# A change to a kernel

A Trainium2 kernel in raw Bass. Each change is traced through the code before it is run; then its result is given, and at the end why.

## The inputs

From the reference program:

~~~python
kernel_name = 'mk_prb_d1_jaxref_r4_178fbd'
_drawn_inputs = setup_inputs
def setup_inputs(seed: int=0):
    np.random.seed(seed)
    _w = jnp.asarray
    def _L0_attn_setup():
        import jax, jax.numpy as jnp
        import numpy as np
        B, T, DM = (4, 512, 256)
        H, DK, DV = (16, 64, 64)
        key = jax.random.key(seed)
        ks = jax.random.split(key, 6)
        s = 0.02
        x = jax.random.normal(ks[0], (B, T, DM), dtype=jnp.float32)
        Wq = jax.random.normal(ks[1], (H, DM, DK), dtype=jnp.float32) * s
        Wk = jax.random.normal(ks[2], (H, DM, DK), dtype=jnp.float32) * s
        Wv = jax.random.normal(ks[3], (H, DM, DV), dtype=jnp.float32) * s
        Wo = jax.random.normal(ks[4], (H * DV, DM), dtype=jnp.float32) * s
        bo = jnp.zeros((DM,), dtype=jnp.float32)
        return {'x': x, 'Wq': Wq, 'Wk': Wk, 'Wv': Wv, 'Wo': Wo, 'bo': bo}
    _L0_attn_in = _L0_attn_setup()
    def _L0_ffn_setup():
        import jax, jax.numpy as jnp
        import numpy as np
        B, S, D = (2, 512, 256)
        I = 128
        E = 16
        TOP_K = 2
        def _mlp(x, wg, wu, wd):
            return jnp.einsum('bsi,id->bsd', jax.nn.silu(x @ wg) * (x @ wu), wd)
        key = jax.random.key(seed)
        ks = jax.random.split(key, 10)
        sc_d = 1.0 / np.sqrt(D)
        sc_i = 1.0 / np.sqrt(I)
        return {'x': jax.random.normal(ks[0], (B, S, D), dtype=jnp.float32), 'gate_w': jax.random.normal(ks[1], (D, E), dtype=jnp.float32) * sc_d, 'gate_b': jnp.zeros((E,), dtype=jnp.float32), 'shared_wg': jax.random.normal(ks[2], (D, I), dtype=jnp.float32) * sc_d, 'shared_wu': jax.random.normal(ks[3], (D, I), dtype=jnp.float32) * sc_d, 'shared_wd': jax.random.normal(ks[4], (I, D), dtype=jnp.float32) * sc_i, 'experts_wg': jax.random.normal(ks[5], (E, D, I), dtype=jnp.float32) * sc_d, 'experts_wu': jax.random.normal(ks[6], (E, D, I), dtype=jnp.float32) * sc_d, 'experts_wd': jax.random.normal(ks[7], (E, I, D), dtype=jnp.float32) * sc_i}
    _L0_ffn_in = _L0_ffn_setup()
    _d = {'L0_attn_x': _L0_attn_in['x'], 'L0_attn_Wq': _L0_attn_in['Wq'], 'L0_attn_Wk': _L0_attn_in['Wk'], 'L0_attn_Wv': _L0_attn_in['Wv'], 'L0_attn_Wo': _L0_attn_in['Wo'], 'L0_attn_bo': _L0_attn_in['bo'], 'L0_ffn_gate_w': _L0_ffn_in['gate_w'], 'L0_ffn_gate_b': _L0_ffn_in['gate_b'], 'L0_ffn_shared_wg': _L0_ffn_in['shared_wg'], 'L0_ffn_shared_wu': _L0_ffn_in['shared_wu'], 'L0_ffn_shared_wd': _L0_ffn_in['shared_wd'], 'L0_ffn_experts_wg': _L0_ffn_in['experts_wg'], 'L0_ffn_experts_wu': _L0_ffn_in['experts_wu'], 'L0_ffn_experts_wd': _L0_ffn_in['experts_wd']}
    _x0 = _d['L0_attn_x']
    _d['L0_attn_x'] = jax.random.normal(jax.random.fold_in(jax.random.key(seed), 1), (16, 512, 256), dtype=_x0.dtype)
    del _x0
    return _d
def setup_inputs(seed=0):
    import zlib
    import numpy as np
    out = dict(_drawn_inputs(seed))
    spreads = {'L0_attn_bo': (0.0, 0.379), 'L0_ffn_gate_b': (0.0, 0.1)}
    factors = {'L0_attn_Wq': 8.0, 'L0_attn_Wk': 8.0, 'L0_attn_Wv': 5.061, 'L0_attn_Wo': 5.084}
    for name, (base, spread) in spreads.items():
        noise = np.random.default_rng([zlib.crc32(name.encode()), seed]).standard_normal(out[name].shape)
        drawn = base * np.exp(spread * noise) if base else spread * noise
        out[name] = jnp.asarray(drawn.astype(out[name].dtype))
    for name, factor in factors.items():
        out[name] = (out[name] * factor).astype(out[name].dtype)
    return out
~~~

## The kernel

This version passes the check below. Parts that the changes do not touch are left out, as marked.

~~~python
from contextlib import ExitStack
import numpy as np
import concourse.bass as bass
from concourse import mybir
F32 = mybir.dt.float32
F32R = mybir.dt.float32r
BF16 = mybir.dt.bfloat16
I32 = mybir.dt.int32
ALU = mybir.AluOpType
ACT = mybir.ActivationFunctionType
AX = mybir.AxisListType
P = 128
B, T, D = 16, 512, 256
H, DK = 16, 64
E, FF = 16, 128
KD = D // P
QT = T // P
NTOK = B * T
TT = NTOK // P
PAIRS = H // 2
HALVES = 2
HI, LO = 0, 1
SCALE = DK ** -0.5
EPS = 1e-5
MASKED = -1e30
SLOT_TILE = 256
SUB = SLOT_TILE // P
SLOT_TILES = 2 * NTOK // SLOT_TILE + E
SLOTS = SLOT_TILES * SLOT_TILE
WPART = KD * FF
WROW = 3 * WPART
PASSES = ((HI, HI), (LO, HI), (HI, LO))
START = 1
DMA = 16
def gate_cols(k):
    return slice(k * FF, (k + 1) * FF)
def up_cols(k):
    return slice(WPART + k * FF, WPART + (k + 1) * FF)
DOWN_COLS = slice(2 * WPART, 3 * WPART)
def wait_apart(eng, semaphore, value, begun):
    value = eng.to_reg(value)
    eng.wait_ge(begun, 1)
    eng.wait_ge(semaphore, value)
def stage_a(nc, ins, dram, keep):
    begun = keep["begun"]
    with ExitStack() as ctx:
        def sb(name, shape, dt=F32):
            return ctx.enter_context(nc.sbuf_tensor("a_" + name, shape, dt))
        def pb(name, shape, dt=F32):
            return ctx.enter_context(nc.psum_tensor("a_" + name, shape, dt))
        def sem(name):
            return ctx.enter_context(nc.semaphore("a_" + name))
# ... lines 53 to 78 left out
        before = sb("before", [P, P], BF16)
# ... lines 80 to 126 left out
        ZERO_PARTS = SLOTS * D // (P * 2048)
# ... lines 128 to 146 left out
        with nc.Block() as block:
# ... lines 148 to 185 left out
            def _(pool):
                for counter in (xn_done, xt_ready, lg_out, lt_out, *xnt_stored, *xn_stored, lo_done):
                    pool.sem_inc(counter, START)
                pool.memset(begun_at[:, :], 0.0).then_inc(begun, 1)
                pool.memset(gate_w[:, :, :], 0.0).then_inc(made, 1)
                pool.memset(zeros[:, :], 0.0).then_inc(zeroed, 1)
                pool.memset(eps[:, :], EPS).then_inc(made, 1)
                pool.memset(ones[:, :], 1.0).then_inc(made, 1)
                pool.memset(ones_b[:, :], 1.0).then_inc(made, 1)
                pool.memset(before[:, :], 1.0).then_inc(made, 1)
                pool.memset(ident[:, :], 0.0).then_inc(made, 1)
                pool.memset(keep["mask"][:, :], 0.0).then_inc(made, 1)
                pool.wait_ge(made, 7)
                pool.affine_select(out=before[:, :], in_=before[:, :], compare_op=ALU.is_gt, fill=0.0, base=0,
                                   pattern=[[1, P]], channel_multiplier=-1).then_inc(made, 1)
                pool.affine_select(out=ident[:, :], in_=ident[:, :], compare_op=ALU.not_equal, fill=1.0, base=0,
                                   pattern=[[-1, P]], channel_multiplier=1).then_inc(made, 1)
                pool.affine_select(out=keep["mask"][:, T - P:T], in_=keep["mask"][:, T - P:T], compare_op=ALU.is_ge,
                                   fill=MASKED, base=0, pattern=[[-1, P]], channel_multiplier=1).then_inc(made, 1)
                pool.iota(rank_i[:, :], pattern=[[-1, E]], base=E, channel_multiplier=0).then_inc(made, 1)
                pool.iota(tile_i[:, :], pattern=[[SLOT_TILE, SLOT_TILES]], base=0, channel_multiplier=0).then_inc(made, 1)
                pool.iota(row_i[:, :], pattern=[[0, 1]], base=0, channel_multiplier=1).then_inc(made, 1)
                for n, (_, view, parts) in enumerate(loads):
                    pool.wait_ge(stage_hi, n + 1)
                    src = view if len(parts[HI].shape) == 3 else view.rearrange("p (j h) d -> p j h d", h=2)
                    pool.tensor_tensor(parts[LO], src, parts[HI].bitcast(F32), ALU.subtract).then_inc(stage_used, 1)
                pool.wait_ge(shared_hi, 1)
                pool.tensor_tensor(shared[:, LO, :], shared_in[:, :], shared[:, HI, :].bitcast(F32), ALU.subtract
                                   ).then_inc(shared_split, 1)
# ... lines 215 to 272 left out
                def normalise(b, loads, r, free):
                    dve.wait_ge(std_done, b + 1)
                    dve.reciprocal(rstd[r][:, :], std[r][:, :]).then_inc(rstd_done, 1)
                    dve.wait_ge(rstd_done, b + 1)
                    dve.wait_ge(xn_stored[r], START + (loads - 1) * DMA)
                    if free is not None:
                        dve.wait_ge(xt_ready, free)
                    for q in range(QT):
                        last = dve.tensor_scalar(xn[r][:, q, :], x_in[r][:, q, :], mean_var[r][:, q, 0:1],
                                                 rstd[r][:, q:q + 1], ALU.subtract, ALU.mult)
                    last.then_inc(xn_done, 1)
# ... lines 284 to 364 left out
            def _(pe):
                pe.wait_ge(made, MADE)
                pe.wait_ge(gw_split, 1)
                with pe.Fori(0, B // 2) as g:
                    for r in range(2):
                        b = g * 2 + r
# ... lines 371 to 393 left out
                for n in range(2):
                    pe.matmul(xt_ps[0][:, n, :], before[:, :], flat[:, n * T:(n + 1) * T], start=True, stop=True)
                    last = pe.matmul(xt_ps[1][:, n, :], ones_b[:, :], flat[:, n * T:(n + 1) * T], start=True, stop=True)
                last.then_inc(rank_ready, 1)
MADE = 13
def stage_b(nc, ins, dram, keep):
    begun = keep["begun"]
    with ExitStack() as ctx:
        def sb(name, shape, dt=F32):
            return ctx.enter_context(nc.sbuf_tensor("b_" + name, shape, dt))
        def pb(name, shape, dt=F32):
            return ctx.enter_context(nc.psum_tensor("b_" + name, shape, dt))
        def sem(name):
            return ctx.enter_context(nc.semaphore("b_" + name))
        DEEP = 4
# ... lines 409 to 435 left out
        SCATTERS = 2 * QT
        def batches(eng, step):
            with eng.Fori(0, B // DEEP - 1) as g:
                for r in range(DEEP):
                    step(g * DEEP + r, g, r, lambda a: True)
            for r in range(DEEP):
                step(B - DEEP + r, B // DEEP - 1, r, lambda a, r=r: r + a < DEEP)
        def round_of(g, r, ahead):
            return g + (r + ahead) // DEEP
        with nc.Block() as block:
            @block.sync
            def _(sp):
# ... lines 448 to 453 left out
                def pack(expert):
                    for n, name in enumerate(("wg", "wu", "wd")):
                        to = dram["experts"][bass.ds(expert, 2), :, n * WPART:(n + 1) * WPART]
                        src = ins["L0_ffn_experts_" + name][bass.ds(expert, 2), :, :]
                        for k in range(KD if n < 2 else 1):
                            part = (to[:, :, k * FF:(k + 1) * FF], src[:, k * P:(k + 1) * P, :]) if n < 2 else (to, src)
                            sp.dma_start(*part).then_inc(packed, DMA)
                def step(b, g, r, there):
# ... lines 462 to 484 left out
            def _(pool):
                for counter in (gu_ready, hidden_done, base_done, y_ready, *base_stored, xt_done):
                    pool.sem_inc(counter, START)
                with pool.Fori(0, B // DEEP) as g:
                    for r in range(DEEP):
                        wait_apart(pool, rows_loaded[r], (g + 1) * DMA, begun)
                        wait_apart(pool, placed, (g * DEEP + r + 1) * 2, begun)
                        for q in range(QT):
                            for n in range(2):
                                pool.indirect_dma_start(
                                    out=dram["queued"][:, :],
                                    out_offset=bass.IndirectOffsetOnAxis(ap=place[r][:, n, q:q + 1], axis=0),
                                    in_=rows[r][:, q, :], in_offset=None,
                                    bounds_check=SLOTS - 1, oob_is_err=False).then_inc(queued[r], DMA)
                for r in range(DEEP):
                    pool.wait_ge(queued[r], B // DEEP * SCATTERS * DMA)
            @block.tensor
            def _(pe):
                def transposes(b, g, r):
                    pe.wait_ge(rows_loaded[r], (g + 1) * DMA)
                    pe.wait_ge(xt_done, START + b * KD)
                    for k in range(KD):
                        for q in range(QT):
                            last = pe.transpose(xt_ps[:, k, q * P:(q + 1) * P], rows[r][:, q, k * P:(k + 1) * P],
                                                ident[:, :])
                        last.then_inc(xt_ready, 1)
                def step(b, g, r, there):
                    pe.wait_ge(xt_done, START + (b + 1) * KD)
                    pe.wait_ge(hidden_done, START + b)
                    for to, cols in ((gate_ps[r % 2], gate_cols), (up_ps[r % 2], up_cols)):
                        n = 0
                        for k in range(KD):
                            for wa, xb in PASSES:
                                n += 1
                                last = pe.matmul(to[:, :], w[:, wa, cols(k)], xt[r % 2][:, xb, k, :], start=(n == 1),
                                                 stop=(n == KD * len(PASSES)))
                    last.then_inc(gu_ready, 1)
                    if there(1):
                        transposes(b + 1, round_of(g, r, 1), (r + 1) % DEEP)
                    pe.wait_ge(hs_done, b + 1)
                    pe.wait_ge(base_done, START + b)
                    for q in range(QT):
                        for n, (ha, wb) in enumerate(PASSES):
                            last = pe.matmul(y_ps[:, q, :], hs[r % 2][:, ha, q * P:(q + 1) * P], w[:, wb, DOWN_COLS],
                                             start=(n == 0), stop=(n == len(PASSES) - 1))
                    last.then_inc(y_ready, 1)
                transposes(0, 0, 0)
                batches(pe, step)
            @block.scalar
            def _(act):
                def split_xt(b, r):
                    for k in range(KD):
                        act.wait_ge(xt_ready, b * KD + k + 1)
                        act.activation(xt[r % 2][:, HI, k, :], xt_ps[:, k, :], ACT.Copy).then_inc(xt_hi, 1)
                def step(b, g, r, there):
                    act.wait_ge(gu_ready, START + b + 1)
                    act.activation(tanh[:, :], gate_ps[r % 2][:, :], ACT.Tanh, scale=0.5).then_inc(tanh_done, 1)
                    if there(1):
                        split_xt(b + 1, r + 1)
                    act.wait_ge(hidden_done, START + b + 1)
                    act.wait_ge(y_ready, START + b)
                    act.activation(hs[r % 2][:, HI, :], hidden[r % 2][:, :], ACT.Copy).then_inc(hs_hi, 1)
                split_xt(0, 0)
                batches(act, step)
            @block.vector
            def _(dve):
                def look_up(b, g, r):
                    dve.wait_ge(rows_loaded[r], (g + 1) * DMA)
                    for n in range(2):
                        dve.tensor_copy(place[r][:, n, :], keep["slot"][n][:, bass.ds(b * QT, QT)]).then_inc(placed, 1)
# ... lines 555 to 559 left out
                def step(b, g, r, there):
                    if there(2):
                        look_up(b + 2, round_of(g, r, 2), (r + 2) % DEEP)
                    dve.wait_ge(tanh_done, b + 1)
                    dve.scalar_tensor_tensor(gated[:, :], tanh[:, :], 1.0, gate_ps[r % 2][:, :], ALU.add, ALU.mult
# ... lines 565 to 584 left out
                dve.wait_ge(bo_loaded, DMA)
                look_up(0, 0, 0)
                look_up(1, 0, 1)
                split_xt(0, 0)
                batches(dve, step)
def stage_c(nc, dram, keep):
    begun = keep["begun"]
    with ExitStack() as ctx:
        def sb(name, shape, dt=F32):
            return ctx.enter_context(nc.sbuf_tensor("c_" + name, shape, dt))
        def pb(name, shape, dt=F32):
            return ctx.enter_context(nc.psum_tensor("c_" + name, shape, dt))
        def sem(name):
            return ctx.enter_context(nc.semaphore("c_" + name))
        DEEP = 4
        FETCH = 6
# ... lines 601 to 623 left out
        ROUNDS = SLOT_TILES // DEEP
        def ticks(eng, before, tick):
            for t in range(-before, 0):
                tick(t, -1, t % DEEP, lambda a, t=t: t + a >= 0)
            with eng.Fori(0, ROUNDS - 2) as g:
                for r in range(DEEP):
                    tick(g * DEEP + r, g, r, lambda a: True)
            for t in range(SLOT_TILES - 2 * DEEP, SLOT_TILES):
                tick(t, t // DEEP, t % DEEP, lambda a, t=t: t + a < SLOT_TILES)
        def round_of(g, r, ahead):
            return g + (r + ahead) // DEEP
        with nc.Block() as block:
            @block.sync
            def _(sp):
                def load(t, r):
                    sp.dma_start(x[r][:, :, :], dram["queued"][bass.ds(t * SLOT_TILE, SLOT_TILE), :]
                                 .rearrange("(s p) d -> p s d", p=P)).then_inc(x_loaded[r], DMA)
                def tick(t, g, r, there):
                    if there(FETCH):
                        wait_apart(sp, xt_ready, START + t + FETCH - DEEP + 1, begun)
                        load(t + FETCH, (r + FETCH) % DEEP)
                    wait_apart(sp, y_done, START + t + 1, begun)
                    sp.dma_start(dram["routed"][bass.ds(t * SLOT_TILE, SLOT_TILE), :]
                                 .rearrange("(s p) d -> p s d", p=P), y[r][:, :, :]).then_inc(y_stored[r], DMA)
                for t in range(FETCH):
                    if t >= DEEP:
                        sp.wait_ge(xt_ready, START + t - DEEP + 1)
                    load(t, t % DEEP)
                ticks(sp, 0, tick)
                for r in range(DEEP):
                    sp.wait_ge(y_stored[r], START + ROUNDS * DMA)
            @block.gpsimd
            def _(pool):
                for counter in (xt_ready, gu_ready, y_ready, xt_done, hidden_done, y_done, down_split, *y_stored, w_split):
                    pool.sem_inc(counter, START)
                def gather(t, r):
                    wait_apart(pool, row_done, t + 1, begun)
                    pool.indirect_dma_start(
                        out=w_in[r][:, :], out_offset=None, in_=dram["experts"].rearrange("e p n -> (e p) n"),
                        in_offset=bass.IndirectOffsetOnAxis(ap=row[r][:, 0:1], axis=0),
                        bounds_check=E * P - 1, oob_is_err=False).then_inc(w_loaded[r], DMA)
                def split(t, r):
                    wait_apart(pool, w_hi, t + 1, begun)
                    cols = slice(0, 2 * WPART)
                    pool.tensor_tensor(w[r][:, LO, cols], w_in[r][:, cols], w[r][:, HI, cols].bitcast(F32), ALU.subtract
                                       ).then_inc(w_split, 1)
                def tick(t, g, r, there):
                    if there(3):
                        split(t + 3, (r + 3) % DEEP)
                    if there(FETCH):
                        wait_apart(pool, w_split, START + t + 3, begun)
                        wait_apart(pool, down_split, START + t + 3, begun)
                        gather(t + FETCH, (r + FETCH) % DEEP)
                for r in range(DEEP):
                    gather(r, r)
                for r in range(3):
                    split(r, r)
                    if r + DEEP < FETCH:
                        wait_apart(pool, w_split, START + r + 1, begun)
                        wait_apart(pool, down_split, START + r + 1, begun)
                        gather(r + DEEP, r)
                ticks(pool, 0, tick)
            @block.tensor
# ... lines 687 to 756 left out
            def _(dve):
                def look_up(t, r):
                    dve.tensor_copy(row[r][:, :], keep["weight_row"][:, bass.ds(t, 1)]).then_inc(row_done, 1)
                def tick(t, g, r, there):
                    if there(0) and there(FETCH):
                        dve.wait_ge(w_loaded[(r + 2) % DEEP], (round_of(g, r, 2) + 1) * DMA)
                        look_up(t + FETCH, (r + FETCH) % DEEP)
                    if there(2):
                        dve.wait_ge(xt_hi, t + 3)
# ... lines 766 to 785 left out
                for t in range(FETCH):
                    if t >= DEEP:
                        dve.wait_ge(w_loaded[t % DEEP], DMA)
                    look_up(t, t % DEEP)
                for t in range(3):
                    split_down(t, t)
                ticks(dve, 2, tick)
def stage_d(nc, dram, keep, out):
    begun = keep["begun"]
    with ExitStack() as ctx:
        def sb(name, shape, dt=F32):
            return ctx.enter_context(nc.sbuf_tensor("d_" + name, shape, dt))
        def sem(name):
            return ctx.enter_context(nc.semaphore("d_" + name))
# ... lines 800 to 819 left out
        def bank(name):
            return ctx.enter_context(nc.psum_tensor("d_" + name, [P, T], F32))
# ... lines 822 to 836 left out
        norm_done = sem("norm_done")
        t_ready = [sem(f"t_ready{h}") for h in range(2)]
        t_out = [sem(f"t_out{h}") for h in range(2)]
        o_ready, o_hi, o_out = sem("o_ready"), sem("o_hi"), sem("o_out")
        placed, gathered, shared_out = sem("placed"), sem("gathered"), sem("shared_out")
        weighted, first_added, routed_added = sem("weighted"), sem("first_added"), sem("routed_added")
        out_d = out.rearrange("b (q p) d -> b p q d", p=P)
        vp_loaded = [sem(f"vp_loaded{r}") for r in range(2)]
        k_copied = [sem(f"k_copied{r}") for r in range(2)]
        V_GROUPS = 2 * QT
        T_FIRST = V_GROUPS // 2
        M = 2
        OUT_VIA = (M, 1, 0, M)
        T_USES = [QT * PAIRS + V_GROUPS // 2 + OUT_VIA.count(h) for h in range(2)]
        PROJ = 2 * PAIRS
        M_USES = PROJ + QT // 2
        M_OUTS = 2 * PROJ + QT // 2
        M_FIRST = 4
        GATHERS = 2 * QT
        K_COLS = [max(2 * P, (i + 1) * P) for i in range(QT)]
        def unit(b, jp, r):
            return b * PAIRS + jp * 2 + r
        def head_half(h):
            return slice(h * DK, (h + 1) * DK)
        with nc.Block() as block:
            @block.sync
            def _(sp):
                def load_weights(which, pair):
                    sp.dma_start(w_pair[which][:, :, :, :].rearrange("p s k n -> p (s k n)").bitcast(F32),
                                 keep["wqk"][:, bass.ds(pair, 1), which, :, :, :].rearrange("p j s k n -> p (j s k n)").bitcast(F32)
                                 ).then_inc(w_loaded[which], DMA)
                def load_xnt(batch):
                    for k in range(KD):
                        sp.dma_start(xnt[:, :, k, :].bitcast(F32), dram["xnt"][bass.ds(batch, 1)].rearrange(
                            "b p (a k t) -> (b p) a k t", a=HALVES, k=KD)[:, :, k, :]).then_inc(xnt_loaded[k], DMA)
                def load_v_pair(pair, r):
                    sp.dma_start(vp[:, r, :, :], v[:, :, bass.ds(pair * P, P)]).then_inc(vp_loaded[r], DMA)
                def copy_keys(r):
                    for h in range(2):
# ... lines 876 to 886 left out
                sp.wait_ge(m_ready, 3)
                load_weights(1, 2)
                sp.wait_ge(m_ready, 4)
                load_weights(0, 2)
                sp.wait_ge(m_hi, 6)
                copy_keys(1)
                for h in range(2):
                    sp.wait_ge(t_out[h], T_FIRST)
                load_v_pair(0, 0)
                with sp.Fori(0, B) as b:
                    def load_v(un, r):
                        wait_apart(sp, o_ready, START + b * PAIRS + un, begun)
                        load_v_pair(un + 1, 1 - r)
                    def load_keys(un, pair):
                        wait_apart(sp, m_ready, M_FIRST + b * M_USES + un * 2 + 1, begun)
                        load_weights(1, pair)
                    def copy_split_keys(un, r):
                        wait_apart(sp, m_hi, 2 * M_FIRST + (b * PAIRS + un) * 4 + 2, begun)
                        copy_keys(r)
                    def load_queries(un, pair):
                        wait_apart(sp, m_ready, M_FIRST + b * M_USES + un * 2 + 2, begun)
                        load_weights(0, pair)
                    wait_apart(sp, m_out, b * M_OUTS + 2 * M_FIRST, begun)
                    wait_apart(sp, t_out[1], b * T_USES[1] + T_FIRST, begun)
                    sp.dma_start(base[:, :, :], dram["base"][bass.ds(b, 1)].rearrange("b p q d -> (b p) q d")
                                 ).then_inc(base_loaded, DMA)
                    with sp.Fori(0, PAIRS // 2 - 2) as jp:
                        for r in range(2):
                            un = jp * 2 + r
# ... lines 916 to 925 left out
                    copy_split_keys(PAIRS - 3, 1)
                    wait_apart(sp, m_ready, M_FIRST + b * M_USES + (PAIRS - 3) * 2 + 2, begun)
                    load_xnt((b + 1) & (B - 1))
                    load_weights(0, 0)
                    load_v(PAIRS - 2, 0)
                    load_keys(PAIRS - 2, 1)
                    copy_split_keys(PAIRS - 2, 0)
                    load_queries(PAIRS - 2, 1)
                    load_keys(PAIRS - 1, 2)
                    copy_split_keys(PAIRS - 1, 1)
                    load_queries(PAIRS - 1, 2)
                    for h in range(2):
                        wait_apart(sp, t_out[h], b * T_USES[h] + QT * PAIRS + 2 * T_FIRST, begun)
                    load_v_pair(0, 0)
                    wait_apart(sp, t_out[1], (b + 1) * T_USES[1] + T_FIRST, begun)
                    wait_apart(sp, m_out, (b + 1) * M_OUTS + 2 * M_FIRST, begun)
                    sp.dma_start(out_d[bass.ds(b, 1)].rearrange("b p q d -> (b p) q d"), summed[:, :, :]
                                 ).then_inc(stored, DMA)
                sp.wait_ge(stored, START + B * DMA)
                sp.wait_ge(vp_loaded[0], (B * PAIRS // 2 + 1) * DMA)
                sp.wait_ge(vp_loaded[1], B * PAIRS // 2 * DMA)
                for r in range(2):
                    sp.wait_ge(k_copied[r], (B * PAIRS // 2 + 1) * 2 * DMA)
                sp.wait_ge(w_loaded[0], (B * PAIRS + 3) * DMA)
                sp.wait_ge(w_loaded[1], (B * PAIRS + 3) * DMA)
            @block.tensor
            def _(pe):
                def project(which, loaded, before, xnts=None):
                    pe.wait_ge(w_loaded[which], loaded)
                    if before is not None:
                        pe.wait_ge(m_hi, before[0])
                        pe.wait_ge(m_out, before[1])
                    n = 0
                    for k in range(KD):
                        if xnts is not None:
                            pe.wait_ge(xnt_loaded[k], xnts * DMA)
                        for wa, xb in PASSES:
# ... lines 963 to 966 left out
                def scores(r, i, outs, before):
                    if outs is not None:
                        pe.wait_ge(m_out, outs[0])
                        pe.wait_ge(k_copied[r], outs[1])
                    for h in range(2):
                        if before is not None:
                            pe.wait_ge(s_out, before * 2 + h + 1)
                        cols = K_COLS[i]
                        for hl in range(HALVES):
                            last = pe.matmul(s_ps[i % 2][h][:, 0:cols], qs[r][h][:, i * P:(i + 1) * P],
                                             ks[r][h][hl][:, 0:cols], start=(hl == 0), stop=(hl == 1))
                        last.then_inc(s_ready, 1)
                def transposes(i, step_no, uses):
                    for h in range(2):
                        pe.wait_ge(norm_done, step_no * 2 + h + 1)
                        pe.wait_ge(t_out[h], uses[h])
                        for j in range(i + 1):
                            last = pe.transpose(t_ps[h][:, j * P:(j + 1) * P], probs[i][h][:, j * P:(j + 1) * P], ident[:, :])
                        last.then_inc(t_ready[h], 1)
                def weigh(r, i, u, uses, copied):
                    if i == 0:
                        pe.wait_ge(o_out, START + u)
                        pe.wait_ge(vp_loaded[r], copied)
                    for h in range(2):
                        pe.wait_ge(t_out[h], uses[h] + 1)
                    for j in range(i + 1):
                        for h in range(2):
                            last = pe.matmul(o_ps[head_half(h), i * P:(i + 1) * P], vp[:, r, j, head_half(h)],
                                             probs_t[h][i % 2][:, j, :], start=(j == 0), stop=(j == i))
                    if i == QT - 1:
                        last.then_inc(o_ready, 1)
                def project_v(first_uses):
                    for g in range(V_GROUPS):
                        tok, half = divmod(g, 2)
                        if first_uses is not None:
                            pe.wait_ge(t_out[half], first_uses[half] + tok)
                        elif tok:
                            pe.wait_ge(t_out[half], tok)
                        n = 0
                        for k in range(KD):
                            for xa, wb in PASSES:
                                n += 1
                                last = pe.matmul(t_ps[half][:, :], xnt[:, xa, k, tok * P:(tok + 1) * P],
                                                 wv[:, wb, k, half * T:(half + 1) * T], start=(n == 1),
                                                 stop=(n == KD * len(PASSES)))
                        last.then_inc(t_ready[half], 1)
                def project_out(b, t_uses, outs):
                    for q, via in enumerate(OUT_VIA):
                        if via == M:
                            to, ready = m_ps, m_ready
                            pe.wait_ge(m_out, outs + OUT_VIA[:q].count(M))
                        else:
                            to, ready = t_ps[via], t_ready[via]
                            pe.wait_ge(t_out[via], t_uses[via])
                        for j in range(PAIRS):
                            if j == PAIRS - 1 and q == 0:
                                pe.wait_ge(o_out, START + (b + 1) * PAIRS)
                            elif j == 0 and q == 0:
                                pe.wait_ge(o_out, START + (b + 1) * PAIRS - 1)
                            for n, (oa, wb) in enumerate(PASSES):
                                last = pe.matmul(to[:, 0:D], out_t[oa][:, j, q * P:(q + 1) * P], wo[:, wb, j, :],
                                                 start=(j == 0 and n == 0),
                                                 stop=(j == PAIRS - 1 and n == len(PASSES) - 1))
                        last.then_inc(ready, 1)
                for k in range(KD):
                    pe.wait_ge(xnt_loaded[k], DMA)
                project_v(None)
                project(1, DMA, None)
                project(0, DMA, (2, 2))
                pe.wait_ge(cleared, 2)
                project(1, 2 * DMA, (4, 4))
                project(0, 2 * DMA, (6, 6))
                scores(0, 0, (4, 2 * DMA), None)
                scores(0, 1, None, None)
                scores(0, 2, None, 0)
                with pe.Fori(0, B) as b:
                    with pe.Fori(0, PAIRS // 2) as jp:
                        for r in range(2):
                            un = jp * 2 + r
                            u = unit(b, jp, r)
                            his = 2 * M_FIRST + b * 2 * PROJ + un * 4
                            outs = 2 * M_FIRST + b * M_OUTS + un * 4
                            def uses(i):
                                return [T_FIRST + b * T_USES[h] + un * QT + i for h in range(2)]
                            for i in range(QT):
                                transposes(i, u * QT + i, uses(i))
                                if i == 0:
                                    scores(r, QT - 1, None, u * QT + 1)
                                else:
                                    scores(1 - r, i - 1, (outs, (b * (PAIRS // 2) + jp + 1 + r) * 2 * DMA) if i == 1 else None,
                                           u * QT + i + 1)
                                if i == 0:
                                    project(1, (u + 3) * DMA, (his, outs), b + 1 + ((un + 2) >> 3))
                                if i:
                                    weigh(r, i - 1, u, uses(i - 1), (b * (PAIRS // 2) + jp + 1) * DMA)
                                if i == 2:
                                    project(0, (u + 3) * DMA, (his + 2, outs + 2))
                            weigh(r, QT - 1, u, uses(QT - 1), None)
                    v_uses = [T_FIRST + b * T_USES[h] + QT * PAIRS for h in range(2)]
                    project_v(v_uses)
                    project_out(b, [uses + T_FIRST for uses in v_uses], 2 * M_FIRST + b * M_OUTS + 2 * PROJ)
            @block.scalar
            def _(act):
                def split_keys(r, ready):
                    act.wait_ge(m_ready, ready)
                    for h in range(2):
                        act.activation(ks[r][h][HI][head_half(h), :], m_ps[head_half(h), :], ACT.Copy).then_inc(m_hi, 1)
                def split_queries(r, ready):
                    act.wait_ge(m_ready, ready)
                    for h in range(2):
                        act.activation(qs[r][h][head_half(h), :], m_ps[head_half(h), :], ACT.Copy).then_inc(m_hi, 1)
                def exponentials(i, step_no):
                    act.wait_ge(bias_done, step_no + 1)
                    for h in range(2):
                        part = probs[i][h][:, 0:(i + 1) * P]
                        act.activation(part, part, ACT.Exp, bias=bias[i][:, h:h + 1], scale=SCALE,
                                       accum_out=total[i][:, h:h + 1]).then_inc(exp_done, 1)
                def take_v(copied, ready):
                    for r in range(2) if copied is not None else ():
                        act.wait_ge(vp_loaded[r], copied)
                    for tok in range(QT):
                        act.wait_ge(t_ready[0], ready + tok + 1)
                        act.activation(v[:, tok, 0:T], t_ps[0][:, :], ACT.Copy).then_inc(t_out[0], 1)
                take_v(None, 0)
                split_keys(0, 1)
                split_queries(0, 2)
                split_keys(1, 3)
                split_queries(1, 4)
                for i in range(2):
                    exponentials(i, i)
                with act.Fori(0, B) as b:
                    with act.Fori(0, PAIRS // 2) as jp:
                        for r in range(2):
                            u = unit(b, jp, r)
                            for i in range(QT):
                                act.wait_ge(t_ready[0], T_FIRST + b * T_USES[0] + (jp * 2 + r) * QT + i + 1)
                                act.activation(probs_t[0][i % 2][:, 0:i + 1, :], t_ps[0][:, 0:(i + 1) * P].rearrange(
                                    "p (j n) -> p j n", n=P), ACT.Copy).then_inc(t_out[0], 1)
                                ready = M_FIRST + b * M_USES + (jp * 2 + r) * 2
                                if i == 1:
                                    split_keys(r, ready + 1)
                                if i == 3:
                                    split_queries(r, ready + 2)
                                exponentials((i + 2) % QT, u * QT + i + 2)
                            act.wait_ge(o_ready, START + u + 1)
                            act.activation(out_t[HI][:, bass.ds(jp * 2 + r, 1), :].rearrange("p a t -> p (a t)"),
                                           o_ps[:, :], ACT.Copy).then_inc(o_hi, 1)
                    take_v((b + 1) * (PAIRS // 2) * DMA, T_FIRST + b * T_USES[0] + QT * PAIRS)
            @block.vector
            def _(dve):
                def split_keys(r, his):
                    for h in range(2):
                        dve.wait_ge(m_hi, his + h + 1)
                        dve.tensor_tensor(ks[r][h][LO][head_half(h), :], m_ps[head_half(h), :],
                                          ks[r][h][HI][head_half(h), :].bitcast(F32), ALU.subtract).then_inc(m_out, 1)
                def split_queries(r, his):
                    for h in range(2):
                        dve.wait_ge(m_hi, his + h + 1)
                        dve.tensor_tensor(qs[r][h][head_half(1 - h), :], m_ps[head_half(h), :],
                                          qs[r][h][head_half(h), :].bitcast(F32), ALU.subtract).then_inc(m_out, 1)
# ... lines 1127 to 1137 left out
                def invert(i, step_no):
                    dve.wait_ge(exp_done, step_no * 2 + 2)
                    dve.reciprocal(inverse[i][:, :], total[i][:, :]).then_inc(inverse_done, 1)
                def take_v(copied, ready):
                    for r in range(2) if copied is not None else ():
                        dve.wait_ge(vp_loaded[r], copied)
                    for tok in range(QT):
                        dve.wait_ge(t_ready[1], ready + tok + 1)
                        dve.tensor_copy(v[:, tok, T:2 * T], t_ps[1][:, :]).then_inc(t_out[1], 1)
                def look_up(batch):
                    for n in range(2):
                        dve.tensor_copy(place[:, n, :], keep["slot"][n][:, bass.ds(batch * QT, QT)]).then_inc(placed, 1)
                look_up(0)
                take_v(None, 0)
                split_keys(0, 0)
                split_queries(0, 2)
                split_keys(1, 4)
                split_queries(1, 6)
                for i in range(3):
                    maxima(i, i)
                for i in range(2):
                    invert(i, i)
                with dve.Fori(0, B) as b:
                    with dve.Fori(0, PAIRS // 2) as jp:
                        for r in range(2):
                            u = unit(b, jp, r)
                            for i in range(QT):
                                dve.wait_ge(t_ready[1], T_FIRST + b * T_USES[1] + (jp * 2 + r) * QT + i + 1)
                                dve.tensor_copy(probs_t[1][i % 2][:, 0:i + 1, :], t_ps[1][:, 0:(i + 1) * P].rearrange(
                                    "p (j n) -> p j n", n=P)).then_inc(t_out[1], 1)
                                if i == 1:
                                    split_keys(r, 2 * M_FIRST + u * 4)
                                if i == 3:
                                    split_queries(r, 2 * M_FIRST + u * 4 + 2)
                                if i in (0,):
                                    maxima((i + 3) % QT, u * QT + i + 3,
                                           lambda: invert((i + 2) % QT, u * QT + i + 2))
                                else:
                                    maxima((i + 3) % QT, u * QT + i + 3)
                                    invert((i + 2) % QT, u * QT + i + 2)
                            dve.wait_ge(o_hi, u + 1)
                            dve.tensor_tensor(out_t[LO][:, bass.ds(jp * 2 + r, 1), :].rearrange("p a t -> p (a t)"),
                                              o_ps[:, :], out_t[HI][:, bass.ds(jp * 2 + r, 1), :].rearrange(
                                                  "p a t -> p (a t)").bitcast(F32), ALU.subtract).then_inc(o_out, 1)
                    dve.wait_ge(routed_added, START + b)
                    for n in range(2):
                        dve.tensor_copy(share[:, n, :], keep["weight"][n][:, bass.ds(b * QT, QT)]).then_inc(shared_out, 1)
                    dve.wait_ge(gathered, (b + 1) * GATHERS * DMA)
                    look_up((b + 1) & (B - 1))
                    take_v((b + 1) * (PAIRS // 2) * DMA, T_FIRST + b * T_USES[1] + QT * PAIRS)
                    dve.wait_ge(routed_added, START + b + 1)
                    dve.wait_ge(stored, START + b * DMA)
                    for q, via in enumerate(OUT_VIA):
                        if via == M:
                            dve.wait_ge(m_ready, M_FIRST + (b + 1) * M_USES - OUT_VIA[q + 1:].count(M))
                        else:
                            dve.wait_ge(t_ready[via], T_FIRST + (b + 1) * T_USES[via])
                        dve.tensor_tensor(summed[:, q, :], (m_ps if via == M else t_ps[via])[:, 0:D], base[:, q, :],
                                          ALU.add).then_inc(m_out if via == M else t_out[via], 1)
            @block.gpsimd
            def _(pool):
                for counter in (o_out, o_ready, stored, routed_added):
                    pool.sem_inc(counter, START)
                def gather(nth):
                    wait_apart(pool, placed, (nth + 1) * 2, begun)
                    for q in range(QT):
                        for n in range(2):
                            pool.indirect_dma_start(
                                out=routed[:, n, q, :], out_offset=None, in_=dram["routed"][:, :],
                                in_offset=bass.IndirectOffsetOnAxis(ap=place[:, n, q:q + 1], axis=0),
                                bounds_check=SLOTS - 1, oob_is_err=False).then_inc(gathered, DMA)
                gather(0)
                def normalise(i, step_no):
                    wait_apart(pool, inverse_done, step_no + 1, begun)
                    for h in range(2):
                        part = probs[i][h][:, 0:(i + 1) * P]
                        pool.tensor_scalar(part, part, inverse[i][:, h:h + 1], 1.0, ALU.mult, ALU.mult).then_inc(norm_done, 1)
                for r in range(2):
                    for h in range(2):
                        last = pool.memset(ks[r][h][LO][head_half(1 - h), :].bitcast(F32), 0.0)
                    last.then_inc(cleared, 1)
                normalise(0, 0)
                with pool.Fori(0, B) as b:
                    with pool.Fori(0, PAIRS // 2) as jp:
                        for r in range(2):
                            for i in range(QT):
                                normalise((i + 1) % QT, unit(b, jp, r) * QT + i + 1)
                    wait_apart(pool, shared_out, (b + 1) * 2, begun)
                    wait_apart(pool, base_loaded, (b + 1) * DMA, begun)
                    wait_apart(pool, gathered, (b + 1) * GATHERS * DMA, begun)
                    for n in range(2):
                        for q in range(QT):
                            last = pool.tensor_scalar(routed[:, n, q, :], routed[:, n, q, :], share[:, n, q:q + 1], 1.0,
                                                      ALU.mult, ALU.mult)
                        last.then_inc(weighted, 1)
                    wait_apart(pool, weighted, (b + 1) * 2, begun)
                    pool.tensor_tensor(base[:, :, :], base[:, :, :], routed[:, 0, :, :], ALU.add).then_inc(first_added, 1)
                    wait_apart(pool, first_added, b + 1, begun)
                    pool.tensor_tensor(base[:, :, :], base[:, :, :], routed[:, 1, :, :], ALU.add).then_inc(routed_added, 1)
                    wait_apart(pool, routed_added, START + b + 1, begun)
                    gather(b + 1)
                pool.wait_ge(gathered, (B + 1) * GATHERS * DMA)
def program(nc, ins, out):
    with ExitStack() as ctx:
        def sb(name, shape, dt=F32):
            return ctx.enter_context(nc.sbuf_tensor(name, shape, dt))
        dram = {
            "xn": nc.dram_tensor("xn_rows", [B, P, QT, D], F32).ap(),
            "xnt": nc.dram_tensor("xnt_split", [B, P, HALVES * KD * T], F32).ap(),
            "base": nc.dram_tensor("base_rows", [B, P, QT, D], F32).ap(),
            "experts": nc.dram_tensor("expert_rows", [E, P, WROW], F32).ap(),
            "queued": nc.dram_tensor("queued_rows", [SLOTS, D], F32).ap(),
            "routed": nc.dram_tensor("routed_rows", [SLOTS, D], F32).ap(),
        }
        keep = {
            "begun": ctx.enter_context(nc.semaphore("begun")),
# ... lines 1254 to 1267 left out
NAMES = ["L0_attn_x", "L0_attn_Wq", "L0_attn_Wk", "L0_attn_Wv", "L0_attn_Wo", "L0_attn_bo", "L0_ffn_gate_w",
         "L0_ffn_gate_b", "L0_ffn_shared_wg", "L0_ffn_shared_wu", "L0_ffn_shared_wd", "L0_ffn_experts_wg",
         "L0_ffn_experts_wu", "L0_ffn_experts_wd"]
def kernel(**inputs):
    import concourse.bacc as bacc
    from concourse.bass_utils import run_bass_kernel_spmd
    nc = bacc.Bacc("TRN2", target_bir_lowering=False, num_devices=1)
    arrays, ins = {}, {}
    for name in NAMES:
        a = np.ascontiguousarray(inputs[name])
        arrays[f"in_{name}"] = a
        ins[name] = nc.dram_tensor(f"in_{name}", a.shape, mybir.dt.from_np(a.dtype), kind="ExternalInput").ap()
    out = nc.dram_tensor("out_0", (B, T, D), F32, kind="ExternalOutput").ap()
    program(nc, ins, out)
    result = run_bass_kernel_spmd(nc, [arrays], core_ids=[0])
    return result.results[0]["out_0"]
~~~

## The check

Each version is built for the chip and then run in the instruction-level simulator with its race detector on. The run must end, and the outputs must be finite and agree with the reference within bounds. A version can fail by a data race, a semaphore race, a deadlock, NaN or inf, wrong values, a read of memory that it has not written, or a refusal by the build. The simulator fills memory that was never written with NaN and refuses most reads of bytes that still belong to an earlier tile. The race detector takes semaphore waits and drains, with what follows from them, as order. Queue order serves between TensorE's matmuls and transposes, except in the row-tile case below; on another engine it does not order a compute instruction's write after an earlier compute instruction's read, whatever the distance. It also counts as data races, when nothing orders them, two engines on one PSUM bank and 32-partition quadrant, reads included; two matmuls from different row tiles of one tiling mode into one bank and quadrant; and two Pool instructions in which different Q7 cores both read or both write the same 16 partitions, the cores being counted from each operand's start partition. A wait on an engine's compute instruction covers its earlier compute instructions. Most reads of SBUF or PSUM bytes last written under another tensor's name are refused, padding included.

## Change 1, to the kernel above

~~~diff
--- before.py
+++ after.py
@@ -858,6 +858,8 @@
             return b * PAIRS + jp * 2 + r
         def head_half(h):
             return slice(h * DK, (h + 1) * DK)
+        def v_uses_of(final):
+            return 0 if final else T_FIRST
         with nc.Block() as block:
             @block.sync
             def _(sp):
@@ -893,7 +895,7 @@
                 for h in range(2):
                     sp.wait_ge(t_out[h], T_FIRST)
                 load_v_pair(0, 0)
-                with sp.Fori(0, B) as b:
+                def batch(b, final):
                     def load_v(un, r):
                         wait_apart(sp, o_ready, START + b * PAIRS + un, begun)
                         load_v_pair(un + 1, 1 - r)
@@ -934,15 +936,19 @@
                     load_keys(PAIRS - 1, 2)
                     copy_split_keys(PAIRS - 1, 1)
                     load_queries(PAIRS - 1, 2)
-                    for h in range(2):
-                        wait_apart(sp, t_out[h], b * T_USES[h] + QT * PAIRS + 2 * T_FIRST, begun)
-                    load_v_pair(0, 0)
-                    wait_apart(sp, t_out[1], (b + 1) * T_USES[1] + T_FIRST, begun)
+                    if not final:
+                        for h in range(2):
+                            wait_apart(sp, t_out[h], b * T_USES[h] + QT * PAIRS + 2 * T_FIRST, begun)
+                        load_v_pair(0, 0)
+                    wait_apart(sp, t_out[1], (b + 1) * T_USES[1] + v_uses_of(final), begun)
                     wait_apart(sp, m_out, (b + 1) * M_OUTS + 2 * M_FIRST, begun)
                     sp.dma_start(out_d[bass.ds(b, 1)].rearrange("b p q d -> (b p) q d"), summed[:, :, :]
                                  ).then_inc(stored, DMA)
+                with sp.Fori(0, B - 1) as b:
+                    batch(b, False)
+                batch(B - 1, True)
                 sp.wait_ge(stored, START + B * DMA)
-                sp.wait_ge(vp_loaded[0], (B * PAIRS // 2 + 1) * DMA)
+                sp.wait_ge(vp_loaded[0], B * PAIRS // 2 * DMA)
                 sp.wait_ge(vp_loaded[1], B * PAIRS // 2 * DMA)
                 for r in range(2):
                     sp.wait_ge(k_copied[r], (B * PAIRS // 2 + 1) * 2 * DMA)
@@ -1039,7 +1045,7 @@
                 scores(0, 0, (4, 2 * DMA), None)
                 scores(0, 1, None, None)
                 scores(0, 2, None, 0)
-                with pe.Fori(0, B) as b:
+                def batch(b, final):
                     with pe.Fori(0, PAIRS // 2) as jp:
                         for r in range(2):
                             un = jp * 2 + r
@@ -1063,8 +1069,12 @@
                                     project(0, (u + 3) * DMA, (his + 2, outs + 2))
                             weigh(r, QT - 1, u, uses(QT - 1), None)
                     v_uses = [T_FIRST + b * T_USES[h] + QT * PAIRS for h in range(2)]
-                    project_v(v_uses)
-                    project_out(b, [uses + T_FIRST for uses in v_uses], 2 * M_FIRST + b * M_OUTS + 2 * PROJ)
+                    if not final:
+                        project_v(v_uses)
+                    project_out(b, [uses + v_uses_of(final) for uses in v_uses], 2 * M_FIRST + b * M_OUTS + 2 * PROJ)
+                with pe.Fori(0, B - 1) as b:
+                    batch(b, False)
+                batch(B - 1, True)
             @block.scalar
             def _(act):
                 def split_keys(r, ready):
@@ -1094,7 +1104,7 @@
                 split_queries(1, 4)
                 for i in range(2):
                     exponentials(i, i)
-                with act.Fori(0, B) as b:
+                def batch(b, final):
                     with act.Fori(0, PAIRS // 2) as jp:
                         for r in range(2):
                             u = unit(b, jp, r)
@@ -1111,7 +1121,11 @@
                             act.wait_ge(o_ready, START + u + 1)
                             act.activation(out_t[HI][:, bass.ds(jp * 2 + r, 1), :].rearrange("p a t -> p (a t)"),
                                            o_ps[:, :], ACT.Copy).then_inc(o_hi, 1)
-                    take_v((b + 1) * (PAIRS // 2) * DMA, T_FIRST + b * T_USES[0] + QT * PAIRS)
+                    if not final:
+                        take_v((b + 1) * (PAIRS // 2) * DMA, T_FIRST + b * T_USES[0] + QT * PAIRS)
+                with act.Fori(0, B - 1) as b:
+                    batch(b, False)
+                batch(B - 1, True)
             @block.vector
             def _(dve):
                 def split_keys(r, his):
@@ -1157,7 +1171,7 @@
                     maxima(i, i)
                 for i in range(2):
                     invert(i, i)
-                with dve.Fori(0, B) as b:
+                def batch(b, final):
                     with dve.Fori(0, PAIRS // 2) as jp:
                         for r in range(2):
                             u = unit(b, jp, r)
@@ -1182,18 +1196,22 @@
                     dve.wait_ge(routed_added, START + b)
                     for n in range(2):
                         dve.tensor_copy(share[:, n, :], keep["weight"][n][:, bass.ds(b * QT, QT)]).then_inc(shared_out, 1)
-                    dve.wait_ge(gathered, (b + 1) * GATHERS * DMA)
-                    look_up((b + 1) & (B - 1))
-                    take_v((b + 1) * (PAIRS // 2) * DMA, T_FIRST + b * T_USES[1] + QT * PAIRS)
+                    if not final:
+                        dve.wait_ge(gathered, (b + 1) * GATHERS * DMA)
+                        look_up(b + 1)
+                        take_v((b + 1) * (PAIRS // 2) * DMA, T_FIRST + b * T_USES[1] + QT * PAIRS)
                     dve.wait_ge(routed_added, START + b + 1)
                     dve.wait_ge(stored, START + b * DMA)
                     for q, via in enumerate(OUT_VIA):
                         if via == M:
                             dve.wait_ge(m_ready, M_FIRST + (b + 1) * M_USES - OUT_VIA[q + 1:].count(M))
                         else:
-                            dve.wait_ge(t_ready[via], T_FIRST + (b + 1) * T_USES[via])
+                            dve.wait_ge(t_ready[via], (b + 1) * T_USES[via] + v_uses_of(final))
                         dve.tensor_tensor(summed[:, q, :], (m_ps if via == M else t_ps[via])[:, 0:D], base[:, q, :],
                                           ALU.add).then_inc(m_out if via == M else t_out[via], 1)
+                with dve.Fori(0, B - 1) as b:
+                    batch(b, False)
+                batch(B - 1, True)
             @block.gpsimd
             def _(pool):
                 for counter in (o_out, o_ready, stored, routed_added):
@@ -1217,7 +1235,7 @@
                         last = pool.memset(ks[r][h][LO][head_half(1 - h), :].bitcast(F32), 0.0)
                     last.then_inc(cleared, 1)
                 normalise(0, 0)
-                with pool.Fori(0, B) as b:
+                def batch(b, final):
                     with pool.Fori(0, PAIRS // 2) as jp:
                         for r in range(2):
                             for i in range(QT):
@@ -1234,9 +1252,13 @@
                     pool.tensor_tensor(base[:, :, :], base[:, :, :], routed[:, 0, :, :], ALU.add).then_inc(first_added, 1)
                     wait_apart(pool, first_added, b + 1, begun)
                     pool.tensor_tensor(base[:, :, :], base[:, :, :], routed[:, 1, :, :], ALU.add).then_inc(routed_added, 1)
-                    wait_apart(pool, routed_added, START + b + 1, begun)
-                    gather(b + 1)
-                pool.wait_ge(gathered, (B + 1) * GATHERS * DMA)
+                    if not final:
+                        wait_apart(pool, routed_added, START + b + 1, begun)
+                        gather(b + 1)
+                with pool.Fori(0, B - 1) as b:
+                    batch(b, False)
+                batch(B - 1, True)
+                pool.wait_ge(gathered, B * GATHERS * DMA)
 def program(nc, ins, out):
     with ExitStack() as ctx:
         def sb(name, shape, dt=F32):
~~~

### Trace

1. Hunks in diff order.
   - `v_uses_of(final)` is new: 0 or `T_FIRST`.
   - SP: the `Fori(0, B)` body becomes `batch(b, final)`. The final trip drops the two `t_out[h]` waits and `load_v_pair(0, 0)`, and the `t_out[1]` threshold before the store changes.
   - SP: the loop is `Fori(0, B - 1)` plus `batch(15, True)`, and the closing `vp_loaded[0]` wait loses one DMA.
   - PE: the final trip drops `project_v`, and the `t_uses` passed to `project_out` changes (`t_ps`, `t_ready`).
   - ACT: the final trip drops `take_v` (`v`, `t_ps[0]`, `t_out[0]`).
   - DVE: the final trip drops the `gathered` wait, `look_up` and `take_v`. `look_up` loses its mask, and the `t_ready[via]` threshold changes.
   - Pool: the final trip drops the `routed_added` wait and `gather(b + 1)`, and the closing `gathered` wait drops to `B * GATHERS * DMA`.

2. Constants. QT is 4, PAIRS 8, V_GROUPS 8 and T_FIRST 4. OUT_VIA is (2, 1, 0, 2), so T_USES is [37, 37]. M_USES is 18, M_OUTS 34, M_FIRST 4 and GATHERS 8.

3. `t_ready`: does the new threshold equal the count on both paths?
   - The preamble `project_v(None)` gives 4 per half. A non-final batch adds 32 transposes, 4 V groups and 1 output, so after batch b the count is 4 + 37(b+1): 41 after b=0, 300 after b=7, 559 after b=14. DVE waits `(b + 1) * T_USES[via] + 4`, the same numbers.
   - The final batch starts at 559, adds 32 to reach 591 and 1 output to reach 592. DVE waits 16*37 + 0 = 592. The counts agree.

4. `t_out` in the last `project_out`.
   - `v_uses` is 4 + 555 + 32 = 591 and the addend is 0. `pe.wait_ge(t_out[via], t_uses[via])` therefore waits for every probability copy, ACT's 591 on half 0 and DVE's 591 on half 1.
   - Could PE write a `t_ps` bank while a copy still reads it? The 591st increment belongs to the last copy of that bank, so no. DVE reads `t_ps[0]` only after `t_ready[0]` is 592, which follows PE's wait on ACT. The bank rule in the Trainium skill's PSUM page, that two engines may not touch one bank and quadrant together, is met.

5. `t_out[0]` has two incrementing engines, ACT and DVE (`summed` q=2). Can one stand in for the other? DVE's increment follows `t_ready[0]` = 592, which follows all 591 ACT increments through PE, so the order is fixed. In the non-final case DVE's increment at 41 + 37b is reached after the `take_v` increments by the same chain.

6. SP's final store.
   - It waits `t_out[1]` >= 592 and `m_out` >= 16*34 + 8 = 552.
   - `m_out` counts 8 preamble splits, 16*32 splits and 16*2 outputs, which is 552. The 552nd is DVE's q=3 write of `summed`. All `m_out` increments come from DVE, and a wait on that instruction covers q=0..2, including q=2, which signals only `t_out[0]`. The store sees all four quarters.

7. `m_ps` in the last trip. Key and query prefetch still runs, so PE's `outs` is 8 + 510 + 32 = 550, all splits. q=3 waits 551, after DVE has read q=0. DVE waits `m_ready` 291 and 292, and the total is 4 + 256 + 32 = 292. These close.

8. `vp` loads.
   - Per batch `load_v` gives vp[1] four loads (un 0, 2, 4, 6) and vp[0] three (un 1, 3, 5), taking the partly omitted middle loop as the units it must cover. The tail adds one to vp[0], now in 15 batches only.
   - vp[0] totals 1 + 48 + 15 = 64, and vp[1] 64. PE's last `weigh` asks (60 + 3 + 1) = 64 loads of each. SP's closing waits are `B * PAIRS // 2 * DMA` = 1024 for both. Exact.
   - ACT's and DVE's `vp_loaded` waits went with `take_v`. They guarded overwrites of `v`, and the final trip has none.

9. `xnt`. The final SP batch still calls `load_xnt((b + 1) & (B - 1))`, now 16 & 15 = 0 with a Python integer. PE's `project(1, ...)` in units 6 and 7 waits `b + 1 + ((un + 2) >> 3)` = 17 loads: one initial and 16 more. Nothing is left unsupplied.

10. Routing rows.
    - `look_up(b + 1)` runs for b=0..14, batches 1..15, plus `look_up(0)`: `placed` reaches 32. Pool's `gather` runs for 0..15, and the last asks 16*2 = 32.
    - Each looped `look_up` keeps its `gathered` wait, so `place` is not overwritten under a gather. `gathered` totals 16*8*16 = 2048, which the last batch and the closing wait both ask.
    - With the mask gone, the largest column is 15*4 + 3 = 63, inside TT = 64.

11. `base` and `summed` in the final trip.
    - SP loads `base` after `m_out` >= 15*34 + 8 = 518 and `t_out[1]` >= 559, both reached by batch 14's additions. `base_loaded` reaches 16 loads.
    - Pool then adds, and DVE waits `routed_added` START + 16. The dropped Pool wait on that semaphore only gated the next gather.
    - DVE waits `stored` START + 15*16 before writing `summed`, matching fifteen completed stores.

12. Does removing `project_v` open a cycle? PE's last trip issues prefetched scores and projections before `project_out`, which waits for `m_out` 550 and `o_out` START + 127, then START + 128. DVE posts those before its own waits on outputs, needing only ACT's `m_hi`, `exp_done` and `o_hi`, which ACT issues in its jp loop. SP's keys and queries are issued before its final store wait. No wait points back.

13. Build legality. With b an integer, `wait_apart` receives constants or mixed expressions; `wait_apart(pool, placed, (nth + 1) * 2, begun)` in `gather(0)` already passes a constant to `to_reg`. `bass.ds` with an integer appears in stage_c's unrolled ticks. `unit(15, jp, r)` is an integer plus a register expression, the form `START + b * PAIRS + un` uses. Inner helpers close over the parameter b, and `last`, `u` and `un` are local to each `batch`. The added code uses no new tensor. SP lines in the middle jp loop and `maxima` are partly left out; the diff does not alter them.

14. Weighing. No count is off and no removed wait guards a surviving access. The riskiest point is the last `project_out` writing `t_ps` without the intervening V groups, and `pe.wait_ge(t_out[via], t_uses[via])` at 591 closes it. The residual risk is a builder limit on the peeled copy. The forecast is a pass.

Verdict before the run: it passes the check (chance of passing: 90 in 100).

### Result

The version passed the check.

## Why change 1 passed

A near version deadlocked:

~~~text
DeadlockException: Deadlock detected!
simulate(): machine quiescent with 26 timeline(s) still parked — deadlock:
  core 0 I-3287: parked on SemWait { wait: SyncWait { sync_type: semaphore, id: 206, ant_name: Some("d_t_out0"), wait_mode: sem_ge_reg, wait_value: None, wait_reg: Some("SP_tmp_3282") }, receive_overhead_ns: 0 }
  core 0 I-4082: parked on SemWait { wait: SyncWait { sync_type: semaphore, id: 207, ant_name: Some("d_t_out1"), wait_mode: sem_ge_reg, wait_value: None, wait_reg: Some("PE_tmp_4072") }, receive_overhead_ns: 29 }
[cut]
~~~

From that version to this one (the hunks that bear on the fault; 10 others are left out):

~~~diff
--- before.py
+++ after.py
@@ -1236,5 +1236,5 @@
                     last.then_inc(cleared, 1)
                 normalise(0, 0)
-                def batch(b, last):
+                def batch(b, final):
                     with pool.Fori(0, PAIRS // 2) as jp:
                         for r in range(2):
@@ -1253,5 +1253,5 @@
                     wait_apart(pool, first_added, b + 1, begun)
                     pool.tensor_tensor(base[:, :, :], base[:, :, :], routed[:, 1, :, :], ALU.add).then_inc(routed_added, 1)
-                    if not last:
+                    if not final:
                         wait_apart(pool, routed_added, START + b + 1, begun)
                         gather(b + 1)
~~~

The change could most easily have broken in the Pool's `batch`, where Python scoping decides whether `gather(b + 1)` is emitted. That body binds `last = pool.tensor_scalar(...)` before the test. Named `final`, the flag survives, so `if not final:` is true in the 15 looped batches and false in the peeled one. With `gather(0)` that makes 16 gathers of 8 transfers, 16 * 8 * 16 = 2048, the closing wait.

The near version named the parameter `last`. The assignment overwrote `False` with an instruction object, which evidently tests true, so `if not last:` dropped the gather from the loop body. Only `gather(0)` remained: `gathered` stops at 128. In batch 1 the DVE waits for 256 ahead of `take_v`, so it never empties `t_ps[1]`. PE then parks in `project_v` on `d_t_out1`, and SP parks on `d_t_out0`, likely at 37 + 32 + 8 = 77. The message names these two waits; by the code, the DVE and Pool waits would lie in the cut part. The printed SP, PE, ACT and DVE `batch` bodies do not rebind `last` directly; helpers have their own.

The deciding rule comes from the code as Python: assigning to a parameter replaces it. The counts of the removed and kept waits agree, and the passing run bears them out.

On a chip. No chip run of this version is shown, and a pass in the simulator leaves that open.

The trace in hindsight. The forecast was right. Steps 3, 8 and 10, which recount `t_ready`, `vp_loaded` and `gathered`, decided it.

Three steps are false in a number. Step 4, "ACT's 591 on half 0": ACT makes 4 + 512 + 60 = 576 and the DVE's 15 output additions make up the rest. Step 5 repeats it with "all 591 ACT increments". Step 7, "is 550, all splits": it is 520 splits and 30 output additions. Step 12's "needing only ACT's `m_hi`, `exp_done` and `o_hi`" is too narrow, since the DVE's jp loop also waits on PE's `t_ready[1]`; the finding that no wait points back stands.

Step 13 says `last` is "local to each `batch`" but did not ask whether it collides with the flag's name, the one risk the near version shows. Steps 8 and 13 rested partly on left-out lines. The pass settles the builder doubt about the peeled copy.

To carry over. When a loop body becomes a function with a build-time flag, check that no assignment in that body rebinds the flag's name before a later test, since an emission can vanish from every trip; then recount the waits it fed.
